# A change to a kernel

A Trainium2 kernel in raw Bass. Each change is traced through the code before it is run; then its result is given, and at the end why.

## The inputs

The reference program's inputs, by name, type and shape:

~~~text
L0_attn_x: float32 [16, 256, 128]
L0_attn_ddlerp_w: float32 [128, 128]
L0_attn_mix_r: float32 [128]
L0_attn_mix_k: float32 [128]
L0_attn_mix_v: float32 [128]
L0_attn_mix_g: float32 [128]
L0_attn_mix_w: float32 [128]
L0_attn_r_w: float32 [128, 128]
L0_attn_k_w: float32 [128, 128]
L0_attn_v_w: float32 [128, 128]
L0_attn_g_w: float32 [128, 128]
L0_attn_w_w: float32 [128, 128]
L0_attn_out_w: float32 [128, 128]
L0_attn_gn_weight: float32 [128]
L0_attn_gn_bias: float32 [128]
L0_ffn_w_gate: float32 [352, 128]
L0_ffn_w_up: float32 [352, 128]
L0_ffn_w_down: float32 [128, 352]
L0_c: float32 [16, 128]
L0_wmod: float32 [128, 768]
L1_attn_W_in: float32 [128, 512]
L1_attn_b_in: float32 [512]
L1_attn_conv_w: float32 [256, 1, 4]
L1_attn_conv_b: float32 [256]
L1_attn_W_bc: float32 [256, 512]
L1_attn_b_bc: float32 [512]
L1_attn_log_decay: float32 [256]
L1_attn_W_out: float32 [256, 128]
L1_attn_b_out: float32 [128]
L1_ffn_gate_w: float32 [128, 32]
L1_ffn_shared_gate_w: float32 [128, 256]
L1_ffn_shared_up_w: float32 [128, 256]
L1_ffn_shared_down_w: float32 [256, 128]
L1_ffn_routed_gate_w: float32 [32, 128, 256]
L1_ffn_routed_up_w: float32 [32, 128, 256]
L1_ffn_routed_down_w: float32 [32, 256, 128]
L1_c: float32 [16, 128]
L1_wmod: float32 [128, 768]
~~~

## The kernel

This version passes the check below. Parts that the changes do not touch are left out, as marked.

~~~python
from contextlib import ExitStack, contextmanager
import concourse.bass as bass
from concourse import mybir
F32 = mybir.dt.float32
I32 = mybir.dt.int32
U32 = mybir.dt.uint32
BF16 = mybir.dt.bfloat16
F32R = mybir.dt.float32r
ALU = mybir.AluOpType
ACT = mybir.ActivationFunctionType
AX = mybir.AxisListType
P = 128
B, T, D = 16, 256, 128
NTOK = B * T
BLK = 512
SEQS = BLK // T
TILES = BLK // P
NB = NTOK // BLK
# ... lines 19 to 35 left out
FI = 256
NSLOT = NTILE + E
SA, CA, GA, SB_, CB, GB = range(6)
MAGIC = 2.0 ** 23
def blocks(eng, body, n=NB):
    with eng.Fori(0, n // 2 - 1) as i:
        for u in (0, 1):
            body(i * 2 + u, u, i, True)
    body(n - 2, 0, n // 2 - 1, True)
    body(n - 1, 1, n // 2 - 1, False)
def lagged(eng, main, tail):
    main(0, 0, 0, 2, 0)
    main(1, 1, 0, 2, 1)
    with eng.Fori(0, NB // 2 - 2) as i:
        main(i * 2 + 2, 0, i + 1, 2, 2)
        main(i * 2 + 3, 1, i + 1, 2, 2)
    main(NB - 2, 0, NB // 2 - 1, 1, 2)
    main(NB - 1, 1, NB // 2 - 1, 0, 2)
    tail(NB - 1, 1, NB // 2 - 1)
# ... lines 55 to 61 left out
def blk(j):
    return bass.ds(j * BLK, BLK)
# ... lines 64 to 81 left out
class Norm:
# ... lines 83 to 103 left out
    def setup_act(self, act):
        act.sem_inc(self.s_h, 1)
    def dve_stats(self, dve, j, u):
        for k in range(TILES):
            last = dve.bn_stats(self.stats[:, u, k, :], self.tokens(u, k))
        last.then_inc(self.s_stats, 1)
        dve.wait_ge(self.s_stats, j + 1)
        dve.sem_inc(self.s_seen, 1)
        for k in range(TILES):
            last = dve.bn_aggr(self.mv[:, u, k, :], self.stats[:, u, k, :])
        last.then_inc(self.s_mean, 1)
        dve.wait_ge(self.s_mean, j + 1)
        dve.tensor_scalar(self.ve[:, u, :], self.mv[:, u, :, 1], LN_EPS, None, ALU.add).then_inc(self.s_ve, 1)
# ... lines 117 to 119 left out
    def dve_normalise(self, dve, j, u):
        dve.wait_ge(self.s_rstd, j + 1)
        for k in range(TILES):
            last = dve.tensor_scalar(self.xhat[:, u, k * P:(k + 1) * P], self.tokens(u, k),
                                     self.mv[:, u, k, 0:1], self.rstd[:, u, k:k + 1],
                                     ALU.subtract, ALU.mult)
        last.then_inc(self.s_xhat, 1)
    def pe_turn(self, pe, ident, j, u):
        pe.wait_ge(self.s_xhat, j + 1)
        pe.wait_ge(self.s_h, j + 1)
        for k in range(TILES):
            last = pe.transpose(self.bank[:, k * P:(k + 1) * P], self.xhat[:, u, k * P:(k + 1) * P], ident[:])
        last.then_inc(self.s_turned, 1)
    def act_modulate(self, act, j, u, out):
        act.wait_ge(self.s_turned, j + 1)
        for s in range(SEQS):
            col = j * SEQS + s
            last = act.activation(out(s), self.bank[:, s * T:(s + 1) * T], ACT.Identity,
                                  bias=self.mod[:, self.shift, bass.ds(col, 1)],
                                  scale=self.mod[:, self.scale, bass.ds(col, 1)])
        last.then_inc(self.s_h, 1)
    def h_ready(self, eng, j):
        eng.wait_ge(self.s_h, j + 2)
class Quantise:
# ... lines 144 to 150 left out
    def largest(self, dve, src, s_done, start=0, width=None):
        width = width or src.shape[-1]
        am = self.am[:, start // QBLK:(start + width) // QBLK]
        dve.tensor_reduce(am, self.by_block(src), AX.X, ALU.max, apply_absolute_value=True).then_inc(s_done, 1)
# ... lines 155 to 164 left out
    def rounded(self, eng, chain, base, s_done, between=None):
        eng.tensor_tensor(self.xn, self.xn, self.ex, ALU.add).then_inc(chain, 1)
# ... lines 167 to 182 left out
def setup(nc, a, k, bank, empty, sorted_rows):
    with ExitStack() as ctx:
        sb = lambda n, s, dt=F32: ctx.enter_context(nc.sbuf_tensor("s0_" + n, s, dt))
# ... lines 186 to 207 left out
        with nc.Block() as block:
# ... lines 209 to 249 left out
            def _(act):
# ... lines 251 to 261 left out
                act.dma_start(k["w_bc"][:], a["L1_attn_W_bc"].rearrange("(c p) n -> p c n", p=P)).then_inc(s_l1, 16)
                act.dma_start(k["w_out"][:], a["L1_attn_W_out"].rearrange("(c p) n -> p c n", p=P)).then_inc(s_l1, 16)
# ... lines 264 to 268 left out
                act.activation(conds[:], cond[:], ACT.Silu).then_inc(s_silu, 1)
# ... lines 270 to 310 left out
                c.link(dve.tensor_reduce(e8[:], k["ident"][:].rearrange("p (h v) -> p v h", v=DH), AX.X, ALU.add))
# ... lines 312 to 323 left out
                c.link(dve.tensor_scalar(k["w_out"][:], k["w_out"][:], 0.5, None, ALU.mult))
# ... lines 325 to 328 left out
            def _(pe):
                pe.wait_ge(s_ident, 1)
                pe.wait_ge(s_silu, 1)
                pe.transpose(bank[2][:, 0:2 * B], conds[:], k["ident"][0:2 * B, 0:2 * B]).then_inc(s_condp, 1)
# ... lines 333 to 340 left out
                for m in range(7):
                    pe.transpose(bank[m // 4][:, (m % 4) * P:(m % 4 + 1) * P], raw[:, m, :], k["ident"][:]).then_inc(s_rawp, 1)
                pe.wait_ge(s_ffq, 1)
                for m in range(2):
                    for n, (o, w) in enumerate(FFC):
                        pe.transpose(bank[4 + m][:, o:o + w], ffq[0:w, (3 * m + n) * P:(3 * m + n + 1) * P],
                                     k["ident"][0:w, 0:w]).then_inc(s_ffp, 1)
                for n, (o, w) in enumerate(FFC):
                    pe.transpose(bank[6][0:w, n * P:(n + 1) * P], ffq[:, 6 * P + o:6 * P + o + w], k["ident"][:]).then_inc(s_ffp, 1)
def attention0_in(nc, a, k, bank, out):
# ... lines 351 to 353 left out
    with ExitStack() as ctx:
        sb = lambda n, s, dt=F32: ctx.enter_context(nc.sbuf_tensor("s1_" + n, s, dt))
# ... lines 356 to 361 left out
        norm = Norm(nc, sb, sem, "n", bank[0], k["mod"][0], SA, CA, lambda u, t: x[:, u, t, :])
# ... lines 363 to 369 left out
        before = lambda u: hp[:, u, :, 0:T]
        bias = k["vec"]
        with nc.Block() as block:
# ... lines 373 to 377 left out
            def _(pool):
                pool.sem_inc(s_dec, 1)
# ... lines 380 to 382 left out
                def body(j, u, i, more):
                    if more:
                        norm.pool_rstd(pool, j + 1, 1 - u)
                    pool.wait_ge(s_p, j + 1)
                    pool.tensor_tensor(seqs(qq[:]), before(u), seqs(pp[:]), ALU.add).then_inc(s_q, 1)
                    pool.wait_ge(s_sw, j + 1)
                    pool.tensor_tensor(out[WW][:, blk(j)], sw[:], decay0[:].to_broadcast([P, BLK]), ALU.mult).then_inc(s_dec, 1)
# ... lines 390 to 393 left out
            def _(dve):
                dve.memset(hp[:, :, :, 0:1], 0.0).then_inc(s_pad, 1)
                dve.sem_inc(s_gate, 1)
# ... lines 397 to 400 left out
                def body(j, u, i, more):
# ... lines 402 to 415 left out
                    for n, (what, _) in enumerate(order):
                        col = (0, 1, 2, 3, 4)[what]
                        dve.scalar_tensor_tensor(out=mixed[:, n, :], in0=d2[:], scalar=bias[:, col:col + 1], in1=qq[:],
                                                 op0=ALU.mult, op1=ALU.add).then_inc(s_mix, 1)
                        if n == 3:
                            dve.wait_ge(s_kept, j * n5 + n5 + 3)
                            dve.tensor_tensor(out[GG][:, blk(j)], bank[2 + 2][:], sg[:], ALU.mult).then_inc(s_gate, 1)
                blocks(dve, body)
            @block.scalar
            def _(act):
                norm.setup_act(act)
                act.sem_inc(s_tanh, 1)
                act.sem_inc(s_kept, n5)
# ... lines 429 to 431 left out
                def body(j, u, i, more):
# ... lines 433 to 438 left out
                    for n, (what, _) in enumerate(order):
                        act.wait_ge(s_pr, j * n5 + n + 1)
                        if what == WW:
# ... lines 442 to 444 left out
                            act.sem_inc(s_sw, 1)
                        elif what == GG:
                            act.activation(sg[:], bank[2 + n][:], ACT.Sigmoid).then_inc(s_kept, 1)
                        else:
                            act.activation(out[what][:, blk(j)], bank[2 + n][:], ACT.Copy).then_inc(s_kept, 1)
                blocks(act, body)
            @block.tensor
            def _(pe):
                pe.wait_ge(s_pad, 1)
                norm.pe_turn(pe, k["ident"], 0, 0)
                def body(j, u, i, more):
                    norm.h_ready(pe, j)
                    pe.wait_ge(s_tanh, j + 1)
                    pe.matmul(bank[1][:], k["w0"][:, 0, :], before(u), start=True, stop=True).then_inc(s_ddp, 1)
                    if more:
                        norm.pe_turn(pe, k["ident"], j + 1, 1 - u)
                    for n, (what, place) in enumerate(order):
                        pe.wait_ge(s_mix, j * n5 + n + 1)
                        pe.wait_ge(s_kept, j * n5 + n + 1)
                        if what == GG:
                            pe.wait_ge(s_gate, j + 1)
                        pe.matmul(bank[2 + n][:], k["w0"][:, place, :], mixed[:, n, :], start=True, stop=True).then_inc(s_pr, 1)
                blocks(pe, body)
def attention0_out(nc, a, k, bank, inp, X):
    RR, KK, VV, GG, WW = range(5)
    with ExitStack() as ctx:
        sb = lambda n, s, dt=F32: ctx.enter_context(nc.sbuf_tensor("s2_" + n, s, dt))
# ... lines 472 to 474 left out
        kv, st = (sb(n, [P, 2, BLK]) for n in ("kv", "state"))
# ... lines 476 to 483 left out
        s_o, s_sq, s_var, s_ln, s_r0, s_sqr, s_newton, s_factor, s_rstd, s_t1, s_y = (sem(n) for n in (
            "centred_sum", "square_ready", "variance", "log_ready", "rstd_guess", "guess_set", "newton_error",
            "newton_factor", "rstd_ready", "normed", "gated"))
        s_op, s_xt, s_xT, s_X, s_eps = (sem(n) for n in ("out_product", "x_turned", "xT_ready", "residual_done", "eps_set"))
# ... lines 488 to 490 left out
        with nc.Block() as block:
# ... lines 492 to 496 left out
            def _(pool):
# ... lines 498 to 500 left out
                def lower_parts(j, u):
                    for n, what in enumerate((VV, RR)):
                        pool.wait_ge(s_upper, j * 2 + n + 1)
                        pool.tensor_tensor(lower[:, u, n, :], inp[what][:, blk(j)], upper[:, u, n, :].bitcast(F32), ALU.subtract).then_inc(s_lower, 1)
                def add_pair(j, q):
                    pool.wait_ge(s_prod, j * DH + 2 * q + 4)
                    pool.wait_ge(s_o, j * NSUM + q + 1)
                    pool.tensor_tensor(pair[:, q, :], prod[:, 2 * q % 4, :], prod[:, 2 * q % 4 + 1, :], ALU.add).then_inc(s_pair, 1)
# ... lines 509 to 514 left out
                def main(j, u, i, more, behind):
                    if more:
                        lower_parts(j + 1, 1 - u)
                    add_pair(j, 0)
                    if behind:
                        newton(j - 1)
                    for q in range(1, NPAIR):
                        add_pair(j, q)
# ... lines 523 to 525 left out
            def _(pe):
# ... lines 527 to 546 left out
                def tail_turn(j, u, i):
                    pe.wait_ge(s_x[u], (i + 1) * 16)
                    pe.wait_ge(s_X, j + 1)
# ... lines 550 to 556 left out
                def tail_out(j):
                    pe.wait_ge(s_xT, j + 2)
                    pe.wait_ge(s_y, j + 1)
                    pe.matmul(bank[XB][:], k["w0"][:, 6, :], y[:], start=True, stop=True).then_inc(s_op, 1)
                def main(j, u, i, more, behind):
# ... lines 562 to 587 left out
                pe.sem_inc(s_o, NSUM)
# ... lines 589 to 592 left out
            def _(dve):
                dve.sem_inc(s_kv, 2)
                dve.sem_inc(s_st, 2)
                dve.sem_inc(s_prod, 2)
                dve.sem_inc(s_pair, NPAIR)
                dve.sem_inc(s_t1, 2)
                dve.sem_inc(s_X, 1)
                def upper_parts(j, u):
                    for n, what in enumerate((VV, RR)):
                        dve.tensor_copy(upper[:, u, n, :], inp[what][:, blk(j)]).then_inc(s_upper, 1)
                def take(j, v):
                    dve.wait_ge(s_vb, j * DH + v + 1)
                    dve.wait_ge(s_st, j * DH + v + 1)
                    dve.tensor_tensor(kv[:, v % 2, :], bank[V[v % 2]][:], inp[KK][:, blk(j)], ALU.mult).then_inc(s_kv, 1)
# ... lines 607 to 611 left out
                def read(j, v):
# ... lines 613 to 618 left out
                    dve.tensor_tensor(prod[:, v % 4, :], bank[R[v % 2]][:], st[:, v % 2, :], ALU.mult).then_inc(s_prod, 1)
# ... lines 620 to 623 left out
                def tail_gate(j):
                    dve.wait_ge(s_t1, j + 3)
                    dve.scalar_tensor_tensor(out=y[:], in0=t1[:], scalar=k["vec"][:, 6:7], in1=inp[GG][:, blk(j)],
                                             op0=ALU.add, op1=ALU.mult).then_inc(s_y, 1)
                def tail_residual(j):
# ... lines 629 to 635 left out
                    last.then_inc(s_X, 1)
                def main(j, u, i, more, behind):
                    for v in range(DH):
# ... lines 639 to 645 left out
                        elif behind:
# ... lines 647 to 649 left out
                        if behind and v == 6:
                            tail_norm(j - 1, 1 - u)
                        if behind and v == 7:
                            tail_gate(j - 1)
                        if behind == 2 and v == 2:
# ... lines 655 to 663 left out
                lagged(dve, main, tail)
            @block.scalar
            def _(act):
                act.sem_inc(s_xT, 1)
                act.sem_inc(s_rstd, 1)
                act.preload_act_table_set("natural_log_exp_and_others")
                act.wait_ge(s_eps, 1)
                def tail(j, u, i):
# ... lines 672 to 674 left out
                    act.activation(sq[:], bank[TAIL][:], ACT.Ln, bias=eps[:]).then_inc(s_ln, 1)
                    act.wait_ge(s_rstd, j + 1)
                    act.activation(var[:], bank[TAIL][:], ACT.Identity, bias=eps[:])
# ... lines 678 to 682 left out
                    act.activation(rsq[:], err[:], ACT.Identity, bias=three_halves[:], scale=-0.5).then_inc(s_factor, 1)
                    act.wait_ge(s_xt, j + 1)
                    act.wait_ge(s_X, j + 1)
                    act.activation(xT[:], bank[XB][:], ACT.Copy).then_inc(s_xT, 1)
                blocks(act, lambda j, u, i, more: tail(j, u, i))
class BlockNorm:
    def __init__(self, nc, sb, sem, k, X, turned, bank, mod, shift, scale):
        self.k, self.X, self.turned = k, X, turned
        self.xs = sb("xs", [P, 2, BLK])
        self.s_x = [sem("x_copied0"), sem("x_copied1")]
        self.s_xt = sem("x_turned")
        self.norm = Norm(nc, sb, sem, "n", bank, mod, shift, scale, lambda u, t: turned[:, t * P:(t + 1) * P])
    def sp_copies(self, sp):
        load_pairs(sp, lambda j, u: sp.dma_start(self.xs[:, u, :], self.X[:, blk(j)]).then_inc(self.s_x[u], 16),
                   lambda j: sp.wait_ge(self.s_xt, j + 1))
    def pe_turn_x(self, pe, j, u, i):
        pe.wait_ge(self.s_x[u], (i + 1) * 16)
        for t in range(TILES):
            last = pe.transpose(self.turned[:, t * P:(t + 1) * P], self.xs[:, u, t * P:(t + 1) * P], self.k["ident"][:])
        last.then_inc(self.s_xt, 1)
    def dve_stats(self, dve, j, u):
        dve.wait_ge(self.s_xt, j + 1)
        self.norm.dve_stats(dve, j, u)
    def pool(self, pool):
        self.norm.setup_pool(pool)
        self.norm.pool_rstd(pool, 0, 0)
        blocks(pool, lambda j, u, i, more: self.norm.pool_rstd(pool, j + 1, 1 - u) if more else None)
def mlp0(nc, a, k, bank, X, experts):
    with ExitStack() as ctx:
        sb = lambda n, s, dt=F32: ctx.enter_context(nc.sbuf_tensor("s3_" + n, s, dt))
        sem = ctx.enter_context(phase_semaphores(nc, "s3_"))
        bn = BlockNorm(nc, sb, sem, k, X, bank[0], bank[1], k["mod"][0], SB_, CB)
        norm = bn.norm
        h, ht, hq, hqT = (sb(n, [P, BLK]) for n in ("h", "ht", "hq", "hqT"))
        sg = sb("sg", [P, 2, FF])
        hid, hidq = sb("hid", [P, TILES * FF]), sb("hidq", [P, TILES * FF])
        hidT = sb("hidT", [P, 3, BLK])
        quant_h = Quantise(quant_buffers(sb, "qh", BLK), BLK, hq[:])
# ... lines 721 to 727 left out
        s_hidt, s_hidT, s_down, s_X = (sem(n) for n in ("hidden_turned", "hiddenT_ready", "down_product", "residual_done"))
        H, G, U, TURN, DOWN = bank[2], (bank[3], bank[4]), (bank[5], bank[6]), (bank[3], bank[4], bank[5]), bank[7]
        nt = TILES
        hsteps = Quantise.SCALES + Quantise.SPACING
        with nc.Block() as block:
            @block.sync
            def _(sp):
                bn.sp_copies(sp)
            @block.gpsimd
            def _(pool):
# ... lines 738 to 746 left out
                def main(j, u, i, more, behind):
                    if more == 2:
                        norm.pool_rstd(pool, j + 2, u)
                    if more:
                        values(j + 1)
                lagged(pool, main, lambda j, u, i: None)
            @block.tensor
            def _(pe):
                def turn_h(j):
                    norm.h_ready(pe, j)
                    pe.wait_ge(s_hqT, j + 1)
                    for t in range(nt):
                        last = pe.transpose(H[:, t * P:(t + 1) * P], h[:, t * P:(t + 1) * P], k["ident"][:])
                    last.then_inc(s_ht, 1)
                def turn_hq(j):
                    pe.wait_ge(s_hq, j + 1)
                    for t in range(nt):
                        last = pe.transpose(H[:, t * P:(t + 1) * P], hq[:, t * P:(t + 1) * P], k["ident"][:])
                    last.then_inc(s_hqt, 1)
                def gate_up(j):
                    pe.wait_ge(s_hqT, j + 2)
                    pe.wait_ge(s_hidT, j * 3 + 3)
                    for t in range(nt):
                        pe.wait_ge(s_hid, j * nt + t + 1)
                        x = hqT[:, t * P:(t + 1) * P]
                        pe.matmul(G[t % 2][:, 0:FF], x, k["gu0"][:, 0:FF], start=True, stop=True)
                        pe.matmul(U[t % 2][:, 0:FF], x, k["gu0"][:, FF:2 * FF], start=True, stop=True).then_inc(s_gu, 1)
                def down(j, tiles):
                    pe.wait_ge(s_hidq, j + 1)
                    pe.wait_ge(s_hid, tiles)
                    for c, (o, w) in enumerate(FFC):
                        for t in range(nt):
                            last = pe.transpose(TURN[c][0:w, t * P:(t + 1) * P], hidq[:, t * FF + o:t * FF + o + w], k["ident"][:])
                        last.then_inc(s_hidt, 1)
                    pe.wait_ge(s_X, j + 1)
                    for c, (o, w) in enumerate(FFC):
                        pe.wait_ge(s_hidT, j * 3 + c + 7)
                        mm = pe.matmul(DOWN[:], k["d0"][0:w, c, :], hidT[0:w, c, :], start=(c == 0), stop=(c == 2))
# ... lines 785 to 792 stand in the diff
                def main(j, u, i, more, behind):
                    if more == 2:
                        bn.pe_turn_x(pe, j + 2, u, i + 1)
                    if more:
                        turn_h(j + 1)
                    if behind:
                        down(j - 1, j * nt + nt + 2)
                    if more == 2:
                        norm.pe_turn(pe, k["ident"], j + 2, u)
                    if more:
                        turn_hq(j + 1)
                        gate_up(j + 1)
                lagged(pe, main, lambda j, u, i: down(j, j * nt + nt + 2))
            @block.vector
            def _(dve):
                dve.sem_inc(s_hid, 2)
                dve.sem_inc(s_X, 1)
# ... lines 810 to 817 left out
                def hidden(j, behind=False):
                    for t in range(nt + 1):
# ... lines 820 to 822 left out
                        if t == 0 and behind:
                            residual(j - 2)
# ... lines 825 to 827 left out
                def residual(j):
                    dve.wait_ge(s_down, j + 1)
                    for s in range(SEQS):
                        xb = X[:, bass.ds(j * BLK + s * T, T)]
                        last = dve.scalar_tensor_tensor(out=xb, in0=DOWN[:, s * T:(s + 1) * T],
                                                        scalar=k["mod"][0][:, GB, bass.ds(j * SEQS + s, 1)], in1=xb,
                                                        op0=ALU.mult, op1=ALU.add)
                    last.then_inc(s_X, 1)
                bn.dve_stats(dve, 0, 0)
                norm.dve_normalise(dve, 0, 0)
                bn.dve_stats(dve, 1, 1)
                norm.dve_normalise(dve, 1, 1)
# ... lines 840 to 842 left out
                def main(j, u, i, more, behind):
                    if more:
                        h_scales(j + 1)
                    if more == 2:
                        bn.dve_stats(dve, j + 2, u)
# ... lines 848 to 850 left out
                    if more == 2:
                        norm.dve_normalise(dve, j + 2, u)
                    if more:
                        h_spacing(j + 1)
                    if behind:
                        dve.wait_ge(s_hidt, j * 3)
                    quant_hid.behind_scales(dve, hid[:], s_steps, base, s_hidq)
                    if more:
                        hidden(j + 1, behind)
                    elif behind:
                        residual(j - 1)
                lagged(dve, main, lambda j, u, i: residual(j))
            @block.scalar
            def _(act):
# ... lines 865 to 870 left out
                act.sem_inc(s_hqT, 1)
                act.sem_inc(s_hidT, 6)
                act.preload_act_table(ACT.Silu)
                def modulate(j, u):
                    norm.act_modulate(act, j, u, lambda s: h[:, s * T:(s + 1) * T])
# ... lines 876 to 881 left out
                def silu(j):
                    for t in range(nt):
                        act.wait_ge(s_gu, j * nt + t + 1)
                        act.wait_ge(s_hid, j * nt + t + 1)
                        act.activation(sg[:, t % 2, :], G[t % 2][:, 0:FF], ACT.Silu).then_inc(s_sg, 1)
# ... lines 887 to 890 left out
                modulate(0, 0)
                keep_turned(0)
                modulate(1, 1)
                copy_hq(0)
                silu(0)
                def main(j, u, i, more, behind):
                    if more:
                        keep_turned(j + 1)
                    if behind:
                        copy_hidden(j - 1)
                    if more == 2:
                        modulate(j + 2, u)
                    if more:
                        copy_hq(j + 1)
                        silu(j + 1)
                lagged(act, main, lambda j, u, i: copy_hidden(j))
                act.wait_ge(s_w, 64)
def attention1(nc, k, bank, X):
    with ExitStack() as ctx:
        sb = lambda n, s, dt=F32: ctx.enter_context(nc.sbuf_tensor("s4_" + n, s, dt))
        sem = ctx.enter_context(phase_semaphores(nc, "s4_"))
        bn = BlockNorm(nc, sb, sem, k, X, bank[0], bank[1], k["mod"][1], SA, CA)
        norm = bn.norm
        h = sb("h", [P, BLK])
# ... lines 915 to 921 stand in the diff
        s_bc, s_b, s_st, s_yc, s_y, s_out, s_r, s_X = (sem(n) for n in (
            "bc_product", "b_ready", "state_ready", "yc_ready", "y_ready", "out_product", "r_ready", "residual_done"))
        B_, C_, U_, G_, OUT = (bank[6], bank[7]), (bank[2], bank[3]), (bank[4], bank[5]), (bank[6], bank[7]), bank[2]
        with nc.Block() as block:
            @block.sync
            def _(sp):
                bn.sp_copies(sp)
            @block.gpsimd
            def _(pool):
                bn.pool(pool)
            @block.tensor
            def _(pe):
                def w_in(j):
                    norm.h_ready(pe, j)
                    for m in range(4):
                        if m < 2:
                            pe.wait_ge(s_u, j * 2 + m + 1)
# ... lines 939 to 971 stand in the diff
                dve.sem_inc(s_conv, 1)
                def conv(j):
                    for c in range(2):
                        dve.wait_ge(s_u, j * 2 + c + 3)
                        cc = seqs(cv[:, c, :])
                        for n in range(CONV):
                            src = ups[:, c, :, pad - n:pad - n + T]
                            w = k["conv_w"][:, c, pad - n:pad - n + 1]
                            if n == 0:
                                ins = dve.tensor_scalar(cc, src, w, None, ALU.mult)
                            else:
                                dve.wait_ge(s_cv, j * (2 * pad) + (c * pad + n))
                                ins = dve.scalar_tensor_tensor(out=cc, in0=src, scalar=w, in1=cc, op0=ALU.mult, op1=ALU.add)
                            if n < pad:
                                ins.then_inc(s_cv, 1)
                            else:
# ... lines 988 to 1002 stand in the diff
                        dve.scalar_tensor_tensor(out=yc[:, c, :], in0=C_[c][:], scalar=k["b_bc"][:, 2 + c:3 + c], in1=st[:, c, :],
                                                 op0=ALU.add, op1=ALU.mult).then_inc(s_yc, 1)
                    for c in range(2):
# ... lines 1006 to 1054 stand in the diff
        sem = ctx.enter_context(phase_semaphores(nc, "s5_"))
        bn = BlockNorm(nc, sb, sem, k, X, bank[0], bank[1], k["mod"][1], SB_, CB)
        norm = bn.norm
        h = sb("h", [P, 2, BLK])
        mx, tmx, score = (sb(n, [P, TILES]) for n in ("mx", "tmx", "score"))
        s_ht, s_lg, s_mx, s_lc, s_tmx, s_score, s_rows, s_xk, s_hk = (sem(n) for n in (
            "h_turned", "logit_product", "max_ready", "logits_kept", "tanh_ready", "score_ready", "rows_ready",
            "x_kept", "h_kept"))
        H, LG = bank[2:4], bank[4]
        with nc.Block() as block:
            @block.sync
            def _(sp):
                bn.sp_copies(sp)
            @block.gpsimd
            def _(pool):
                pool.iota(rows[:, :, D], pattern=[[P, NTILE]], base=0, channel_multiplier=1,
                          allow_small_or_imprecise_dtypes=True)
                norm.setup_pool(pool)
                norm.pool_rstd(pool, 0, 0)
                def body(j, u, i, more):
                    if more:
                        norm.pool_rstd(pool, j + 1, 1 - u)
                    pool.wait_ge(norm.s_h, j + 2)
                    pool.tensor_copy(X[:, blk(j)], h[:, u, :]).then_inc(s_hk, 1)
                blocks(pool, body)
            @block.tensor
            def _(pe):
                def turn_x(j, u, i):
                    pe.wait_ge(s_xk, j + 1)
                    bn.pe_turn_x(pe, j, u, i)
                def heads(j, u):
# ... lines 1086 to 1091 left out
                    for t in range(TILES):
                        last = pe.transpose(H[u][:, t * P:(t + 1) * P], h[:, u, t * P:(t + 1) * P], k["ident"][:])
                    last.then_inc(s_ht, 1)
                turn_x(0, 0, 0)
                norm.pe_turn(pe, k["ident"], 0, 0)
                def body(j, u, i, more):
                    if more:
                        turn_x(j + 1, 1 - u, i + u)
                    heads(j, u)
                    if more:
                        norm.pe_turn(pe, k["ident"], j + 1, 1 - u)
                blocks(pe, body)
            @block.vector
            def _(dve):
                dve.sem_inc(s_lc, 1)
                bn.dve_stats(dve, 0, 0)
                norm.dve_normalise(dve, 0, 0)
                def body(j, u, i, more):
                    if more:
                        bn.dve_stats(dve, j + 1, 1 - u)
                    dve.wait_ge(s_lg, j + 1)
                    lg = LG[:, 0:TILES * E].rearrange("p (t e) -> p t e", e=E)
                    dve.tensor_reduce(mx[:], lg, AX.X, ALU.max).then_inc(s_mx, 1)
                    dve.tensor_copy(logits[:, bass.ds(j * (TILES * E), TILES * E)], LG[:, 0:TILES * E]).then_inc(s_lc, 1)
                    if more:
                        norm.dve_normalise(dve, j + 1, 1 - u)
                    dve.wait_ge(s_tmx, j + 1)
                    dve.wait_ge(s_rows, j + 2)
                    dve.tensor_scalar(score[:], tmx[:], 0.5, 0.5, ALU.mult, ALU.add).then_inc(s_score, 1)
                blocks(dve, body)
            @block.scalar
            def _(act):
                norm.setup_act(act)
                act.sem_inc(s_xk, 1)
                act.sem_inc(s_rows, 2)
                act.sem_inc(s_hk, 1)
                act.preload_act_table(ACT.Tanh)
                def keep_x(j):
                    act.wait_ge(bn.s_xt, j + 1)
                    act.wait_ge(norm.s_xhat, j + 1)
                    act.activation(xtok[:, blk(j)], bank[0][:], ACT.Copy).then_inc(s_xk, 1)
                def modulate(j, u):
                    norm.act_modulate(act, j, u, lambda s: h[:, u, s * T:(s + 1) * T])
                keep_x(0)
                modulate(0, 0)
                def body(j, u, i, more):
                    act.wait_ge(s_mx, j + 1)
                    act.activation(tmx[:], mx[:], ACT.Tanh, scale=0.5).then_inc(s_tmx, 1)
                    if more:
                        keep_x(j + 1)
                        act.wait_ge(s_hk, j + 1)
                        modulate(j + 1, 1 - u)
                    act.wait_ge(s_score, j + 1)
                    act.wait_ge(s_ht, j + 1)
                    for t in range(TILES):
                        last = act.activation(rows[:, bass.ds(j * TILES + t, 1), 0:D], H[u][:, t * P:(t + 1) * P].unsqueeze(1),
                                              ACT.Identity, scale=score[:, t:t + 1])
                    last.then_inc(s_rows, 1)
                blocks(act, body)
def route(nc, k, bank, X, xtok, gate, logits, rows, slot, tile_expert, sorted_rows):
    n = NTILE * E
    with ExitStack() as ctx:
        sb = lambda m, s, dt=F32: ctx.enter_context(nc.sbuf_tensor("s6_" + m, s, dt))
# ... lines 1155 to 1163 left out
        sg, hid = sb("sg", [P, 2, BLK]), sb("hid", [P, 2, 2, BLK])
# ... lines 1165 to 1172 left out
        GU, DN, GATE = bank[4:8], bank[0:2], bank[7]
        half = lambda m: slice(m * 512, (m + 1) * 512)
        with nc.Block() as block:
            @block.vector
            def _(dve):
                dve.sem_inc(s_scaled, 2)
                dve.sem_inc(s_sum, 1)
                c = Chain(dve, s_dve)
                c.link(dve.tensor_reduce(mx[:], by_tile(logits[:]), AX.X, ALU.max))
                c.link(dve.tensor_tensor(by_tile(eq[:]), by_tile(logits[:]), mx[:].unsqueeze(2).to_broadcast([P, NTILE, E]), ALU.is_equal))
                c.link(dve.tensor_tensor(by_tile(eq[:]), by_tile(eq[:]), desc_by_tile, ALU.mult))
                c.link(dve.tensor_reduce(mx[:], by_tile(eq[:]), AX.X, ALU.max))
                c.link(dve.tensor_tensor(by_expert(hotb[:]).rearrange("p e t -> p t e"), desc_by_tile,
                                         mx[:].unsqueeze(2).to_broadcast([P, NTILE, E]), ALU.is_equal))
                c.link(dve.tensor_copy(beforeb[:], k["before"][:]))
# ... lines 1188 to 1190 left out
                for m in range(2):
                    c.link(dve.tensor_tensor_scan(cum[:, half(m)], k["reset"][:, half(m)], bank[2 + m][:], 0.0, ALU.mult, ALU.add))
                count = by_expert(cum[:])[:, :, NTILE - 1]
                c.link(dve.tensor_scalar(nt[:], count, 1.0 / P, (P - 1.0) / P - 0.5 + 0.5 / P, ALU.mult, ALU.add))
                c.link(dve.tensor_scalar(nt[:], nt[:], MAGIC, -MAGIC, ALU.add, ALU.add))
                c.link(dve.tensor_tensor_scan(end[:], k["ones"][:, 0:E], nt[:], 0.0, ALU.mult, ALU.add))
                c.link(dve.tensor_tensor(start[:], end[:], nt[:], ALU.subtract))
                c.link(dve.tensor_scalar(start[:], start[:], float(P), None, ALU.mult))
                for m in range(2):
                    c.link(dve.tensor_tensor(cum[:, half(m)], cum[:, half(m)], bank[2 + m][:], ALU.subtract))
                    c.link(dve.tensor_tensor(cum[:, half(m)], cum[:, half(m)], bank[m][:], ALU.add))
                c.link(dve.tensor_tensor(by_expert(cum[:]), by_expert(cum[:]), start[:].unsqueeze(2).to_broadcast([P, E, NTILE]), ALU.add))
# ... lines 1203 to 1211 left out
                def body(j, u, i, more):
                    if more:
                        hidden(j + 1, 1 - u)
                    dve.wait_ge(s_down, j + 1)
                    g = gate[:, bass.ds(j * SEQS, SEQS), :].unsqueeze(2).to_broadcast([P, SEQS, TILES // SEQS, D])
                    d4 = DN[u][:].rearrange("p (s t d) -> p s t d", s=SEQS, d=D)
                    s4 = diag[:].rearrange("p (s t) d -> p s t d", s=SEQS)
                    dve.wait_ge(s_sum, j + 1)
                    dve.tensor_tensor(s4, d4, g, ALU.mult).then_inc(s_scaled, 1)
                    dve.wait_ge(s_scaled, j + 3)
                    dve.tensor_tensor(xtok[:, blk(j)], xtok[:, blk(j)], diag[:].rearrange("p c d -> p (c d)"), ALU.add).then_inc(s_sum, 1)
# ... lines 1223 to 1229 left out
            def _(pe):
# ... lines 1231 to 1240 left out
                def gate_up(j):
                    for m in range(2):
                        pe.wait_ge(s_hid, j * 2 + m + 1)
                        for part in range(2):
                            o = part * FI + m * P
                            mm = pe.matmul(GU[2 * m + part][:], k["sh_gu"][:, o:o + P], X[:, blk(j)], start=True, stop=True)
                        mm.then_inc(s_sh, 1)
                gate_up(0)
                pe.wait_ge(s_slot, 1)
                def body(j, u, i, more):
                    if more:
                        gate_up(j + 1)
                    pe.wait_ge(s_hid, j * 2 + 4)
                    pe.wait_ge(s_scaled, j + 1)
                    for t in range(TILES):
                        for m in range(2):
                            mm = pe.matmul(DN[u][:, t * D:(t + 1) * D], hid[:, u, m, t * P:(t + 1) * P], k["sh_d"][:, m, :],
                                           start=(m == 0), stop=(m == 1))
                    mm.then_inc(s_down, 1)
                blocks(pe, body)
            @block.scalar
            def _(act):
# ... lines 1263 to 1266 left out
                def body(j, u, i, more):
                    for m in range(2):
                        act.wait_ge(s_sh, j * 2 + m + 1)
                        act.wait_ge(s_hid, j * 2 + m + 1)
                        act.activation(sg[:, m, :], GU[2 * m][:], ACT.Silu).then_inc(s_sg, 1)
                blocks(act, body)
            @block.gpsimd
            def _(pool):
                pool.sem_inc(s_hid, 2)
# ... lines 1276 to 1278 left out
                    pool.tensor_tensor(diag[:], k["ident"][:].unsqueeze(1).to_broadcast([P, 4, D]),
                                       k["mod"][1][:, GB, q * 4:(q + 1) * 4].unsqueeze(2).to_broadcast([P, 4, D]), ALU.mult)\
# ... lines 1281 to 1286 left out
def experts_run(nc, k, bank, experts, tile_expert, sorted_rows, routed_rows):
    ew = 2 * FI + 2 * D
    GROUP, BODY, RING = 4, 8, 4
    with ExitStack() as ctx:
        sb = lambda m, s, dt=F32: ctx.enter_context(nc.sbuf_tensor("s7_" + m, s, dt))
# ... lines 1292 to 1301 left out
        XT, GU, HT, DN = bank[0:2], bank[2:4], bank[4:6], bank[6:8]
# ... lines 1303 to 1312 left out
        with nc.Block() as block:
            @block.sync
            def _(sp):
                def free(g):
                    sp.wait_ge(s_xt, g * GROUP + GROUP)
                    sp.sem_inc(s_turned, 1)
# ... lines 1319 to 1323 left out
            def _(pe):
                def expert(n):
                    return pe.value_load(tile_expert[0:1, bass.ds(n, 1)], min_val=0, max_val=E - 1)
                def turn_x(n, s, q):
                    pe.wait_ge(s_x[s // GROUP], q * 16 + 16)
                    pe.wait_ge(s_xT, n + 1)
                    pe.transpose(XT[s % 2][:, 0:P], xt[:, s // GROUP, s % GROUP, 0:D], k["ident"][:]).then_inc(s_xt, 1)
# ... lines 1331 to 1340 left out
                def down(n, u, e):
                    pe.wait_ge(s_hT, n + 3)
                    pe.wait_ge(s_ok, n + 1)
                    for c in range(2):
                        mm = pe.matmul(DN[u][:, 0:D], hT[:, u, c * P:(c + 1) * P], experts[:, bass.ds(e * ew + (2 * FI + c * D), D)],
                                       start=(c == 0), stop=(c == 1))
                    mm.then_inc(s_dn, 1)
# ... lines 1348 to 1362 left out
            def _(act):
                act.sem_inc(s_xT, 2)
                act.sem_inc(s_ok, 2)
# ... lines 1366 to 1369 left out
                def silu(n, u):
                    act.wait_ge(s_gu, n + 1)
                    act.wait_ge(s_hid, n + 1)
                    act.activation(sg[:, u, :], GU[u][:, 0:FI], ACT.Silu).then_inc(s_sg, 1)
# ... lines 1374 to 1388 left out
            def _(dve):
                dve.sem_inc(s_hid, 2)
                dve.sem_inc(s_hT, 2)
# ... lines 1392 to 1409 left out
            def _(pool):
                with pool.Fori(0, NSLOT // BODY) as q:
                    for s in range(BODY):
                        pool.wait_ge(s_ok, q * BODY + (s + 3))
                        pool.wait_ge(s_tok, q * (BODY // GROUP) + (s // GROUP + 1))
                        pool.sem_inc(s_go, 1)
# ... lines 1416 to 1419 left out
def finish(nc, xtok, gate, routed_rows, out):
    with ExitStack() as ctx:
        sb = lambda m, s, dt=F32: ctx.enter_context(nc.sbuf_tensor("s8_" + m, s, dt))
        sem = ctx.enter_context(phase_semaphores(nc, "s8_"))
        y, o = sb("y", [P, 2, BLK]), sb("o", [P, 2, BLK])
        s_y = [sem("y_loaded0"), sem("y_loaded1")]
# ... lines 1426 to 1429 left out
        with nc.Block() as block:
            @block.sync
            def _(sp):
                load_pairs(sp, lambda j, u: sp.dma_start(
                    tiles(y[:, u, :]), routed_rows[bass.ds(j * BLK, BLK), :].rearrange("(t p) d -> p t d", p=P)).then_inc(s_y[u], 16),
                    lambda j: sp.wait_ge(s_ys, j + 1))
            @block.vector
            def _(dve):
                def body(j, u, i, more):
                    g = gate[:, bass.ds(j * SEQS, SEQS), :].unsqueeze(2).to_broadcast([P, SEQS, TILES // SEQS, D])
                    four = lambda x: x.rearrange("p (s t d) -> p s t d", s=SEQS, d=D)
                    dve.wait_ge(s_y[u], i * 16 + 16)
                    dve.wait_ge(s_st[u], i * 16 + 16)
                    dve.tensor_tensor(four(o[:, u, :]), four(y[:, u, :]), g, ALU.mult).then_inc(s_ys, 1)
                    dve.wait_ge(s_ys, j + 1)
                    dve.tensor_tensor(o[:, u, :], o[:, u, :], xtok[:, blk(j)], ALU.add).then_inc(s_o, 1)
                blocks(dve, body)
            @block.scalar
            def _(act):
                for u in (0, 1):
                    act.sem_inc(s_st[u], 16)
                def body(j, u, i, more):
                    act.wait_ge(s_o, j + 1)
                    act.dma_start(ov[:, bass.ds(j * TILES, TILES), :], tiles(o[:, u, :])).then_inc(s_st[u], 16)
# ... lines 1454 to 1456 left out
def program(nc, a, out, sorted_rows, routed_rows):
    with ExitStack() as ctx:
        def sb(name, shape, dt=F32):
            return ctx.enter_context(nc.sbuf_tensor(name, shape, dt))
        bank = [ctx.enter_context(nc.psum_tensor(f"bank{i}", [P, 512], F32)) for i in range(8)]
        k = {
            "ident": sb("ident", [P, P]), "before": sb("before", [P, P]), "ones": sb("ones", [P, P]),
            "desc": sb("desc", [P, E]), "slots": sb("slots", [P, NSLOT]), "vec": sb("vec", [P, 8]),
            "b_in": sb("b_in", [P, 4]), "b_bc": sb("b_bc", [P, 4]), "b_gate": sb("b_gate", [P, 2]),
            "conv_b": sb("conv_b", [P, 2]), "conv_w": sb("conv_w", [P, 2, CONV]), "w_in": sb("w_in", [P, 2 * DI]),
            "w_bc": sb("w_bc", [P, 2, 2 * DI]), "w_out": sb("w_out", [P, 2, D]), "route": sb("route", [P, E]),
# ... lines 1468 to 1470 left out
        X = sb("X", [P, NTOK])
# ... lines 1472 to 1516 left out
~~~

## The check

Each version is built for the chip and then run in the instruction-level simulator with its race detector on. The run must end, and the outputs must be finite and agree with the reference within bounds. A version can fail by a data race, a semaphore race, a deadlock, NaN or inf, wrong values, a read of memory that it has not written, or a refusal by the build. The simulator fills memory that was never written with NaN and refuses most reads of bytes that still belong to an earlier tile.

## Change 1, to the kernel above

~~~diff
--- before.py
+++ after.py
@@ -785,8 +785,8 @@
                     mm.then_inc(s_down, 1)
                 bn.pe_turn_x(pe, 0, 0, 0)
                 norm.pe_turn(pe, k["ident"], 0, 0)
+                bn.pe_turn_x(pe, 1, 1, 0)
                 turn_h(0)
-                bn.pe_turn_x(pe, 1, 1, 0)
                 norm.pe_turn(pe, k["ident"], 1, 1)
                 turn_hq(0)
                 gate_up(0)
@@ -915,7 +915,8 @@
         pad = CONV - 1
         ups = sb("ups", [P, 2, SEQS, pad + T])
         th = sb("th", [P, 2, 2, BLK])
-        cv, us, bs, st, yc = (sb(n, [P, 2, BLK]) for n in ("cv", "us", "bs", "st", "yc"))
+        us = sb("us", [P, 2, 2, BLK])
+        cv, bs, st, yc = (sb(n, [P, 2, BLK]) for n in ("cv", "bs", "st", "yc"))
         r = sb("r", [P, BLK])
         s_pad, s_in, s_u, s_th, s_cv, s_conv, s_us = (sem(n) for n in (
             "pads_zeroed", "in_product", "u_ready", "gate_ready", "conv_steps", "conv_done", "us_ready"))
@@ -939,33 +940,40 @@
                         else:
                             pe.wait_ge(s_th, j * 2 + m - 1)
                         pe.matmul((U_ + G_)[m][:], k["w_in"][:, m * P:(m + 1) * P], h[:], start=True, stop=True).then_inc(s_in, 1)
-                def w_bc(j):
-                    pe.wait_ge(s_th, j * 2 + 4)
+                def w_bc(j, u):
                     pe.wait_ge(s_us, j * 2 + 2)
                     for m in range(4):
                         if m == 2:
                             pe.wait_ge(s_r, j + 1)
                         for c in range(2):
-                            mm = pe.matmul((B_ + C_)[m][:], k["w_bc"][:, c, m * P:(m + 1) * P], us[:, c, :], start=(c == 0), stop=(c == 1))
+                            mm = pe.matmul((B_ + C_)[m][:], k["w_bc"][:, c, m * P:(m + 1) * P], us[:, u, c, :], start=(c == 0), stop=(c == 1))
                         mm.then_inc(s_bc, 1)
                 def w_out(j):
-                    pe.wait_ge(s_y, j * 2 + 2)
+                    pe.wait_ge(s_y, j * 2 + 6)
                     for c in range(2):
                         mm = pe.matmul(OUT[:], k["w_out"][:, c, :], yc[:, c, :], start=(c == 0), stop=(c == 1))
                     mm.then_inc(s_out, 1)
                 bn.pe_turn_x(pe, 0, 0, 0)
                 norm.pe_turn(pe, k["ident"], 0, 0)
+                bn.pe_turn_x(pe, 1, 1, 0)
                 w_in(0)
-                def body(j, u, i, more):
-                    if more:
-                        bn.pe_turn_x(pe, j + 1, 1 - u, i + u)
-                    w_bc(j)
-                    if more:
-                        norm.pe_turn(pe, k["ident"], j + 1, 1 - u)
-                        pe.wait_ge(s_b, j * 2 + 2)
+                norm.pe_turn(pe, k["ident"], 1, 1)
+                def main(j, u, i, more, behind):
+                    if more == 2:
+                        bn.pe_turn_x(pe, j + 2, u, i + 1)
+                    if more:
+                        if behind:
+                            pe.wait_ge(s_b, j * 2)
                         w_in(j + 1)
-                    w_out(j)
-                blocks(pe, body)
+                        pe.wait_ge(s_th, j * 2 + 6)
+                    else:
+                        pe.wait_ge(s_th, j * 2 + 4)
+                    if behind:
+                        w_out(j - 1)
+                    w_bc(j, u)
+                    if more == 2:
+                        norm.pe_turn(pe, k["ident"], j + 2, u)
+                lagged(pe, main, lambda j, u, i: w_out(j))
             @block.vector
             def _(dve):
                 dve.memset(ups[:, :, :, 0:pad], 0.0).then_inc(s_pad, 1)
@@ -988,15 +996,24 @@
                                 ins.then_inc(s_conv, 1)
                 bn.dve_stats(dve, 0, 0)
                 norm.dve_normalise(dve, 0, 0)
+                bn.dve_stats(dve, 1, 1)
+                norm.dve_normalise(dve, 1, 1)
                 conv(0)
-                def body(j, u, i, more):
-                    if more:
-                        bn.dve_stats(dve, j + 1, 1 - u)
+                def residual(j):
+                    dve.wait_ge(s_r, j + 2)
+                    dve.tensor_tensor(X[:, blk(j)], r[:], X[:, blk(j)], ALU.add).then_inc(s_X, 1)
+                def main(j, u, i, more, behind):
+                    if more == 2:
+                        bn.dve_stats(dve, j + 2, u)
+                    if more:
+                        conv(j + 1)
                     for c in range(2):
                         dve.wait_ge(s_b, j * 2 + c + 1)
                         dve.tensor_tensor_scan(st[:, c, :], k["decay1"][:, c, :], bs[:, c, :], 0.0, ALU.mult, ALU.add).then_inc(s_st, 1)
-                    if more:
-                        norm.dve_normalise(dve, j + 1, 1 - u)
+                    if more == 2:
+                        norm.dve_normalise(dve, j + 2, u)
+                    if behind:
+                        residual(j - 1)
                     for c in range(2):
                         dve.wait_ge(s_st, j * 2 + c + 1)
                         dve.wait_ge(s_bc, j * 4 + c + 3)
@@ -1006,49 +1023,55 @@
                         dve.wait_ge(s_yc, j * 2 + c + 1)
                         dve.scalar_tensor_tensor(out=yc[:, c, :], in0=th[:, u, c, :], scalar=1.0, in1=yc[:, c, :],
                                                  op0=ALU.add, op1=ALU.mult).then_inc(s_y, 1)
-                    if more:
-                        conv(j + 1)
-                    dve.wait_ge(s_r, j + 2)
-                    dve.tensor_tensor(X[:, blk(j)], r[:], X[:, blk(j)], ALU.add).then_inc(s_X, 1)
-                blocks(dve, body)
+                lagged(dve, main, lambda j, u, i: residual(j))
             @block.scalar
             def _(act):
                 norm.setup_act(act)
                 act.sem_inc(s_u, 2)
                 act.sem_inc(s_th, 2)
                 act.sem_inc(s_r, 1)
+                act.sem_inc(s_y, 4)
                 act.preload_act_table(ACT.Silu)
                 act.wait_ge(s_pad, 1)
+                def modulate(j, u):
+                    norm.act_modulate(act, j, u, lambda s: h[:, s * T:(s + 1) * T])
                 def keep_in(j, u):
-                    norm.act_modulate(act, j, u, lambda s: h[:, s * T:(s + 1) * T])
                     for c in range(2):
                         act.wait_ge(s_in, j * 4 + c + 1)
                         act.wait_ge(s_conv, j * 2 + 1)
                         act.activation(ups[:, c, :, pad:pad + T], seqs(U_[c][:]), ACT.Identity, bias=k["b_in"][:, c:c + 1]).then_inc(s_u, 1)
                     for c in range(2):
                         act.wait_ge(s_in, j * 4 + c + 3)
+                        act.wait_ge(s_y, j * 2 + 2)
                         act.activation(th[:, u, c, :], G_[c][:], ACT.Tanh, bias=k["b_gate"][:, c:c + 1], scale=0.5).then_inc(s_th, 1)
-                def silu(j):
+                def silu(j, u):
                     for c in range(2):
                         act.wait_ge(s_conv, j * 2 + c + 2)
-                        act.activation(us[:, c, :], cv[:, c, :], ACT.Silu, bias=k["conv_b"][:, c:c + 1]).then_inc(s_us, 1)
-                keep_in(0, 0)
-                silu(0)
-                def body(j, u, i, more):
-                    for c in range(2):
-                        act.wait_ge(s_bc, j * 4 + c + 1)
-                        act.activation(bs[:, c, :], B_[c][:], ACT.Identity, bias=k["b_bc"][:, c:c + 1]).then_inc(s_b, 1)
-                    if more:
-                        keep_in(j + 1, 1 - u)
+                        act.activation(us[:, u, c, :], cv[:, c, :], ACT.Silu, bias=k["conv_b"][:, c:c + 1]).then_inc(s_us, 1)
+                def keep_out(j):
                     act.wait_ge(s_out, j + 1)
                     for s in range(SEQS):
                         seq = bass.ds(j * SEQS + s, 1)
                         last = act.activation(r[:, s * T:(s + 1) * T], OUT[:, s * T:(s + 1) * T], ACT.Identity,
                                               bias=k["gab"][:, seq], scale=k["mod"][1][:, GA, seq])
                     last.then_inc(s_r, 1)
-                    if more:
-                        silu(j + 1)
-                blocks(act, body)
+                modulate(0, 0)
+                keep_in(0, 0)
+                modulate(1, 1)
+                silu(0, 0)
+                def main(j, u, i, more, behind):
+                    if more:
+                        keep_in(j + 1, 1 - u)
+                    if behind:
+                        keep_out(j - 1)
+                    for c in range(2):
+                        act.wait_ge(s_bc, j * 4 + c + 1)
+                        act.activation(bs[:, c, :], B_[c][:], ACT.Identity, bias=k["b_bc"][:, c:c + 1]).then_inc(s_b, 1)
+                    if more:
+                        silu(j + 1, 1 - u)
+                    if more == 2:
+                        modulate(j + 2, u)
+                lagged(act, main, lambda j, u, i: keep_out(j))
 def experts_in(nc, k, bank, X, logits, rows, xtok):
     with ExitStack() as ctx:
         sb = lambda n, s, dt=F32: ctx.enter_context(nc.sbuf_tensor("s5_" + n, s, dt))
~~~

### Trace

1. Hunks in order.
 - mlp0 PE prologue: `bn.pe_turn_x(pe, 1, 1, 0)` moves ahead of `turn_h(0)`. It touches bank 0, `xs`, `s_x[1]` and `s_xt`.
 - attention1 buffers: `us` becomes [P, 2, 2, BLK], which adds 4 KiB per partition.
 - PE: `w_bc(j, u)` loses its `s_th` wait. The `w_out` wait becomes `j * 2 + 6`. The prologue turns block 1, and `lagged` replaces `blocks`, with `w_in(j+1)`, `w_out(j-1)`, `w_bc(j)` in that order.
 - DVE: blocks 0 and 1 are normalised first, `conv(j + 1)` goes before the scans, and `residual(j - 1)` goes before y(j).
 - ACT: `s_y` is primed with 4, and `modulate`, `keep_in`, `silu` and `keep_out` are split and reordered. A `s_y` wait now precedes the `th` write.

2. mlp0: can bank 0 be overwritten too early? `norm.pe_turn(pe, ..., 0, 0)` waits `s_xhat >= 1`, and DVE signals that after its last read of `turned` for block 0. The moved transposes follow it. `turn_x(1)` waits only on the `xs` copy, whose free condition is `s_xt`. `turn_h` uses bank 2. This closes with no cycle.

3. Trip numbers of `lagged`, with NB = 8: main(0), main(1), the Fori giving j = 2..5, main(6) with more 1, main(7) with more 0, then the tail for 7. `bn.pe_turn_x(pe, j + 2, u, i + 1)` waits `s_x[u] >= (i + 2) * 16`. For j=1, block 3 is the second load of parity 1, so 32 is right. For j=5, i=2, block 7 is the fourth load, so 64 is right. `bn.pool` computes rstd for 0..7 with parity equal to the block's, so it also fits the new consumer.

4. Bank 0 and `xhat`. `turn_x(j+2)` follows `pe_turn(j+1)`, which waited `s_xhat >= j + 2`, so all readers of block j+1 are done. `normalise(j+2)` overwrites `xhat[u]`, last read by `pe_turn(j)`. Is that ordered? `bn.dve_stats` waits `s_xt >= j + 3`, incremented by transposes issued after `pe_turn(j)`. The Trainium skill (TensorE: Matmul & The Clock Gate) states that matmuls start and complete in program order, and a transpose is a matmul. Closed.

5. Bank 1 and `h`. `pe_turn(j+2)` waits `s_h >= j + 3`. The prime of 1 plus modulates 0..j+1 gives j+3, so bank 1 has been read. `modulate(j+2)` overwrites `h` after `s_turned >= j + 3`, and those transposes follow `w_in(j+1)` on PE. In the prologue `modulate(1,1)` follows `keep_in(0,0)`, which waited all four `s_in`. Closed.

6. Banks 6 and 7, shared by G and B. w_in(j+1) with `behind` waits `s_b >= j * 2`, which is B(0..j-1) all read by ACT. At j=0 no B exists yet. G(j) must also be read: for m=2 the wait is `s_th >= 2(j+1)+1`, and prime 2 plus 2j plus 1 equals exactly 2j+3. Then w_bc(j) overwrites G(j+1) after `s_th >= j * 2 + 6`, which is 2 + 2(j+2). At j=7 the wait is 18, which is th(7).

7. At j=7 there is no `s_b` wait. Can w_bc(7) hit B(6) while ACT reads it? `w_out(6)` comes first and waits `s_y >= 18`, which is prime 4 plus 14, so y(6) is complete. y(6) follows `dve.wait_ge(s_b, j * 2 + c + 1)` for 13 and 14, so both B(6) reads are done. Closed.

8. Bank 2, shared by C and OUT. w_out(j-1) waits `s_y >= 2j + 4`, equal to 4 + 2j, so the C(j-1) reads on banks 2 and 3 are done. w_bc(j) at m=2 waits `s_r >= j + 1`. Prime 1 plus keep_out 0..j-1 gives j+1, so OUT(j-1) has been read. Banks 4 and 5: w_in(j+1) waits `s_u >= 2j + 3 + m`, and U(j) read brings 2 + 2j + m + 1. Equal.

9. `us`. silu(j+1) writes slot 1-u, last read by w_bc(j-1). ACT has waited `s_bc >= j * 4 + 1`, after w_bc(j-1) in PE order. w_bc(j) waits `s_us >= 2j + 2`, exactly silu(j). Closed.

10. `cv`, single buffered. conv(j+1) now overlaps w_bc(j), and w_in(j+1) no longer stands behind the `s_us` wait. Can it overwrite `cv` before silu(j) reads it? conv(j+1) waits `s_u >= 2j + 5 + c`, met only by keep_in(j+1). On ACT, silu(j) is issued in main(j-1) (or the prologue), before that keep_in. The PSUM page of the Trainium skill calls ScalarE's queue strict FIFO, with engine-attached increments firing on completion. The kernel relies on the same in-order retirement in `act_modulate`, where only `last` increments. `ups` is covered by `s_conv >= 2j + 3`, prime 1 plus both halves of conv(0..j).

11. `bs`, `st`, `yc`, `r`, `th`. bs(j) is written after `s_bc` of j, which follows w_out(j-1) and hence y(j-1) and scan(j-1). yc(j) is written after `s_bc >= 4j + 3`, behind the w_out(j-1) matmuls. Before r(j) is written, ACT waits `s_out >= j + 1`, which needs y(j), and `residual(j - 1)` stands before y(j) on DVE. th(j) replaces th(j-2) after `s_y >= 2j + 2` = 4 + 2(j-1). DVE reads th(j) after s_bc of j, behind PE's `s_th` wait.

12. Is the priming of `s_y` by ACT a semaphore race? `s_y` is otherwise incremented by DVE. The first DVE increment needs C(0), which needs `s_th >= 6`, two ACT writes later than `act.sem_inc(s_y, 4)`. PE's first wait is 6, needing all increments so far. y(j) cannot start before w_out(j-1), as w_bc(j) comes after it, so no later increment can stand in. ACT's wait of 4 at keep_in(1) is met by the prime alone. Closed.

13. Deadlock, middle trip j=3.
 - PE turns block 5, then w_in(4) needs modulate(4), which ends ACT main(2).
 - ACT keep_in(4) needs conv(3) and y(2), both in DVE main(2).
 - DVE conv(4) needs keep_in(4). PE w_out(2) needs y(2). keep_out(2) gives `s_r` 4, so w_bc(3) finishes.
 - DVE scans, normalises block 5, does residual(2), then y(3). pe_turn(5) and modulate(5) follow.
 No edge points backward. In the prologue conv(0) needs keep_in(0), which needs w_in(0), which needs modulate(0), and all are free. The tail waits `s_y >= 20`, `s_out >= 8` and `s_r >= 9`; the counts give 20, 8 and 9.

14. X and space. `residual(j-1)` writes block j-1, whose DMA into `xs` was waited on by PE long before. Later copies read other blocks. The total SBUF sum cannot be formed; the growth is 4 KiB. Operands keep their engines and memories, and every `us` slot is written by silu before w_bc reads it.

15. Weighing: every recomputed count matches its new position. The riskiest new access is conv(j+1) overwriting `cv` after silu(j), closed by `dve.wait_ge(s_u, j * 2 + c + 3)` with ACT's FIFO order. Next is w_bc(7) over B(6), closed by `pe.wait_ge(s_y, j * 2 + 6)`. The forecast is a pass, with small remaining doubt over unprinted lines and the space total.

Verdict before the run: it passes the check (chance of passing: 88 in 100).

### Result

The version passed the check.

## Why change 1 passed

A near version failed with a data race:

~~~text
RaceCondition: Single-core race (core 0)
WRITE(s4_th) without proper synchronization with prior op READ(s4_th) which is DVE instruction #821, but this WRITE is only synchronized with DVE instructions through #818.
Prior Instruction I-4432 : DVE TensorScalarPtr wait:S[s4_yc_ready]>=1 out=[dt.float32@s4_yc_set:[[1024, 128], [1, 512]]] in=[dt.float32@s4_th_set:[[2048, 128], [1, 512]], 1, dt.float32@s4_yc_set:[[1024, 128], [1, 512]]] op0=AluOpType.add reverse0=False op1=AluOpType.mult reverse1=False apply_transpose=False is_tensor_scalar_addr=False is_scalar_tensor_tensor=True is_tensor_tensor_scan=False negate_second_output=False  update:S[s4_y_ready]++1
[cut]
~~~

From that version to this one:

~~~diff
--- before.py
+++ after.py
@@ -950,5 +950,5 @@
                         mm.then_inc(s_bc, 1)
                 def w_out(j):
-                    pe.wait_ge(s_y, j * 2 + 2)
+                    pe.wait_ge(s_y, j * 2 + 6)
                     for c in range(2):
                         mm = pe.matmul(OUT[:], k["w_out"][:, c, :], yc[:, c, :], start=(c == 0), stop=(c == 1))
@@ -1031,4 +1031,5 @@
                 act.sem_inc(s_th, 2)
                 act.sem_inc(s_r, 1)
+                act.sem_inc(s_y, 4)
                 act.preload_act_table(ACT.Silu)
                 act.wait_ge(s_pad, 1)
@@ -1042,4 +1043,5 @@
                     for c in range(2):
                         act.wait_ge(s_in, j * 4 + c + 3)
+                        act.wait_ge(s_y, j * 2 + 2)
                         act.activation(th[:, u, c, :], G_[c][:], ACT.Tanh, bias=k["b_gate"][:, c:c + 1], scale=0.5).then_inc(s_th, 1)
                 def silu(j, u):
~~~

The tightest place is `th`, which has two slots. `keep_in(j)` overwrites the slot that y(j-2) reads. The change puts `keep_in(j + 1, 1 - u)` at the head of ACT's `main`, before `keep_out(j - 1)`, so the `s_out` wait no longer stands between that read and the new write.

What is left does not cover the read. For block 2, `s_conv >= 5` covers conv(0) and conv(1), and `h` needs normalise of block 2. All of these precede y(0) on DVE.

The line `act.wait_ge(s_y, j * 2 + 2)` closes it. With the prime of 4, keep_in(2) waits for 6, which is both y(0) increments. keep_in(0) and keep_in(1) pass on the prime, and PE's count moves to `j * 2 + 6` to match.

The near version lacks these lines. Its message names the DVE read of `s4_th` at `wait:S[s4_yc_ready]>=1`, the first half of y(0), as #821, with the write ordered only through #818. The write is not printed; it is likely the Tanh of keep_in(2). The rule, that an overwrite must be ordered after the last reader, comes from the message and the code.

On a chip. No chip run of this version is shown, and a pass in the simulator leaves that open.

The trace in hindsight. The forecast was right. Step 11 decided it: `s_y >= 2j + 2` = 4 + 2(j-1) recounts as the prime plus both increments of y(0) to y(j-2), the readers of the slot that th(j) replaces. Step 12's account of the priming also holds, except for one count.

Step 12 is false in "two ACT writes later": `s_th` goes from its prime of 2 to 6, so four Tanh writes lie between, those of keep_in(0) and keep_in(1).

Step 15 put `cv` and then bank 6 and 7 first, while the near version broke on `th`; the line guarding it was closed in step 11. The pass settles, for this check, the doubts about unprinted lines and the space total that step 15 left open.

To carry over. When a software pipeline is deepened so that a producer runs ahead of the step whose wait used to cover it, recount for each two-slot buffer which wait orders the overwrite after the last read two blocks back. If a semaphore is primed for that, shift every other wait on it by the same amount.
